# A change to a kernel

A Trainium2 kernel in Tile for eight cores. Each change is traced through the code before it is run; then its result is given, and at the end why.

## The reference

~~~python
import numpy as np
import jax
import jax.numpy as jnp
def _softmax(x, axis=-1):
    return jax.nn.softmax(x, axis=axis)
def _gelu(x):
    return jax.nn.gelu(x, approximate=True)
def _silu(x):
    return jax.nn.silu(x)
def _sigmoid(x):
    return jax.nn.sigmoid(x)
def _layernorm(x, axis=-1, eps=1e-05):
    m = jnp.mean(x, axis=axis, keepdims=True)
    v = jnp.var(x, axis=axis, keepdims=True)
    return (x - m) / jnp.sqrt(v + eps)
def _scatter_add(tgt, idx, src, axis=0):
    return tgt.at[idx].add(src)
def _segment_sum(src, seg, n):
    return jax.ops.segment_sum(src, seg, n)
kernel_name = 'mk_vit_tower_cls_d1_tok_img1024_r4_6f9102'
def setup_float32(seed: int=0):
    np.random.seed(seed)
    _w = jnp.asarray
    def _rec_inputs():
        import jax
        import jax.numpy as jnp
        _rk = jax.random.key(0)
        x = jax.random.uniform(jax.random.fold_in(_rk, 1), (16, 3, 256, 256), jnp.float32, 0.0, 1)
        cls_tok = 0.02 * jax.random.normal(jax.random.fold_in(_rk, 5), (1, 1, 256), jnp.float32)
        return (x, cls_tok)
    x, cls_tok = _rec_inputs()
    def _L0_tok_setup():
        import jax, jax.numpy as jnp
        import numpy as np
        _GRAY_W = (0.2989, 0.587, 0.114)
        key = jax.random.key(0)
        x = jax.random.uniform(key, (32, 3, 256, 256), dtype=jnp.float32)
        sx = jnp.array([[-3.0, 0.0, 3.0], [-10.0, 0.0, 10.0], [-3.0, 0.0, 3.0]], dtype=jnp.float32)
        scharr = jnp.stack([sx, sx.T])[:, None, :, :]
        return {'x': x, 'scharr': scharr}
    _L0_tok_all = _L0_tok_setup()
    _L0_tok_in = {k: v for k, v in _L0_tok_all.items() if k in ('scharr',)}
    del _L0_tok_all
    def _L0_attn_setup():
        import jax, jax.numpy as jnp
        import numpy as np
        KEY_DIM = 256
        SCALE = KEY_DIM ** (-0.5)
        key = jax.random.key(0)
        k1, k2, k3, k4 = jax.random.split(key, 4)
        B, S, E = (4, 512, 256)
        x = jax.random.normal(k1, (B, S, E), dtype=jnp.float32)
        WQ = jax.random.normal(k2, (KEY_DIM, E), dtype=jnp.float32) * E ** (-0.5)
        WK = jax.random.normal(k3, (KEY_DIM, E), dtype=jnp.float32) * E ** (-0.5)
        WV = jax.random.normal(k4, (KEY_DIM, E), dtype=jnp.float32) * E ** (-0.5)
        return {'x': x, 'WQ': WQ, 'WK': WK, 'WV': WV}
    _L0_attn_all = _L0_attn_setup()
    _L0_attn_in = {k: v for k, v in _L0_attn_all.items() if k in ('WQ', 'WK', 'WV')}
    del _L0_attn_all
    def _L0_ffn_setup():
        import jax, jax.numpy as jnp
        import numpy as np
        B, SEQ, DIM = (2, 1024, 256)
        E, S = (8, 128)
        HID = 4 * DIM
        SCALE = DIM ** 0.5
        def rmsnorm(x, gamma):
            n = jnp.linalg.norm(x, axis=-1, keepdims=True)
            return x / jnp.maximum(n, 1e-12) * SCALE * gamma
        key = jax.random.key(0)
        ks = jax.random.split(key, 4)
        w_init = lambda k, shape: jax.random.normal(k, shape, dtype=jnp.float32) * 0.02
        return {'x': jax.random.normal(ks[0], (B, SEQ, DIM), dtype=jnp.float32), 'norm_gamma': jnp.ones((DIM,), jnp.float32), 'slot_norm_gamma': jnp.ones((DIM,), jnp.float32), 'slot_embeds': jax.random.normal(ks[1], (E, S, DIM), dtype=jnp.float32), 'w1': w_init(ks[2], (E, DIM, HID)), 'b1': jnp.zeros((E, HID), jnp.float32), 'w2': w_init(ks[3], (E, HID, DIM)), 'b2': jnp.zeros((E, DIM), jnp.float32)}
    _L0_ffn_all = _L0_ffn_setup()
    _L0_ffn_in = {k: v for k, v in _L0_ffn_all.items() if k in ('norm_gamma', 'slot_norm_gamma', 'slot_embeds', 'w1', 'b1', 'w2', 'b2')}
    del _L0_ffn_all
    return {'x': x, 'cls_tok': cls_tok, 'L0_tok_scharr': _L0_tok_in['scharr'], 'L0_attn_WQ': _L0_attn_in['WQ'], 'L0_attn_WK': _L0_attn_in['WK'], 'L0_attn_WV': _L0_attn_in['WV'], 'L0_ffn_norm_gamma': _L0_ffn_in['norm_gamma'], 'L0_ffn_slot_norm_gamma': _L0_ffn_in['slot_norm_gamma'], 'L0_ffn_slot_embeds': _L0_ffn_in['slot_embeds'], 'L0_ffn_w1': _L0_ffn_in['w1'], 'L0_ffn_b1': _L0_ffn_in['b1'], 'L0_ffn_w2': _L0_ffn_in['w2'], 'L0_ffn_b2': _L0_ffn_in['b2']}
def reference_float32(x, cls_tok, L0_tok_scharr, L0_attn_WQ, L0_attn_WK, L0_attn_WV, L0_ffn_norm_gamma, L0_ffn_slot_norm_gamma, L0_ffn_slot_embeds, L0_ffn_w1, L0_ffn_b1, L0_ffn_w2, L0_ffn_b2):
    import jax
    import jax.numpy as jnp
    def _L0_tok_ref(x, scharr):
        import jax, jax.numpy as jnp
        import numpy as np
        _GRAY_W = (0.2989, 0.587, 0.114)
        w = jnp.asarray(_GRAY_W, dtype=x.dtype)
        gray = jnp.einsum('bchw,c->bhw', x, w)[:, None]
        edges = jax.lax.conv_general_dilated(gray, scharr, window_strides=(1, 1), padding='SAME', dimension_numbers=('NCHW', 'OIHW', 'NCHW'))
        abs_edges = jnp.sqrt(jnp.square(edges))
        edge = abs_edges.sum(axis=1) / 2
        return edge
    def _L0_attn_ref(x, WQ, WK, WV):
        import jax, jax.numpy as jnp
        import numpy as np
        KEY_DIM = 256
        SCALE = KEY_DIM ** (-0.5)
        q = jnp.einsum('bse,ke->bsk', x, WQ)
        k = jnp.einsum('bse,ke->bsk', x, WK)
        v = jnp.einsum('bse,ve->bsv', x, WV)
        scores = jnp.einsum('bsk,btk->bst', q, k) * SCALE
        masked = jnp.where(jnp.tril(scores) == 0, -jnp.inf, scores)
        attn = jax.nn.softmax(masked, axis=-1)
        return jnp.einsum('bst,btv->bsv', attn, v)
    def _L0_ffn_ref(x, norm_gamma, slot_norm_gamma, slot_embeds, w1, b1, w2, b2):
        import jax, jax.numpy as jnp
        import numpy as np
        B, SEQ, DIM = (2, 1024, 256)
        E, S = (8, 128)
        HID = 4 * DIM
        SCALE = DIM ** 0.5
        def rmsnorm(x, gamma):
            n = jnp.linalg.norm(x, axis=-1, keepdims=True)
            return x / jnp.maximum(n, 1e-12) * SCALE * gamma
        xn = rmsnorm(x, norm_gamma)
        sn = rmsnorm(slot_embeds, slot_norm_gamma)
        logits = jnp.einsum('bnd,esd->bnes', xn, sn)
        dispatch = jax.nn.softmax(logits, axis=1)
        b, n, e, s = logits.shape
        combine = jax.nn.softmax(logits.reshape(b, n, e * s), axis=-1)
        slots = jnp.einsum('bnd,bnes->besd', xn, dispatch)
        h = jnp.einsum('besd,edh->besh', slots, w1) + b1[None, :, None, :]
        h = jax.nn.gelu(h, approximate=False)
        eo = jnp.einsum('besh,ehd->besd', h, w2) + b2[None, :, None, :]
        eo = eo.reshape(b, e * s, DIM)
        out = jnp.einsum('bmd,bnm->bnd', eo, combine)
        return out
    h = _L0_tok_ref(x, L0_tok_scharr)
    h = jnp.concatenate([jnp.broadcast_to(cls_tok, (h.shape[0], 1, h.shape[2])), h], axis=1)
    h = h + _L0_attn_ref(_layernorm(h, axis=-1), L0_attn_WQ, L0_attn_WK, L0_attn_WV)
    h = h + _L0_ffn_ref(_layernorm(h, axis=-1), L0_ffn_norm_gamma, L0_ffn_slot_norm_gamma, L0_ffn_slot_embeds, L0_ffn_w1, L0_ffn_b1, L0_ffn_w2, L0_ffn_b2)
    return h
_drawn_inputs = setup_float32
def setup_float32(seed=0):
    import zlib
    import numpy as np
    out = dict(_drawn_inputs(seed))
    spreads = {'L0_ffn_norm_gamma': (1.0, 0.2),
     'L0_ffn_slot_norm_gamma': (1.0, 0.2),
     'L0_ffn_b1': (0.0, 0.658),
     'L0_ffn_b2': (0.0, 0.1)}
    factors = {}
    for name, (base, spread) in spreads.items():
        noise = np.random.default_rng([zlib.crc32(name.encode()), seed]).standard_normal(out[name].shape)
        drawn = base * np.exp(spread * noise) if base else spread * noise
        out[name] = jnp.asarray(drawn.astype(out[name].dtype))
    for name, factor in factors.items():
        out[name] = (out[name] * factor).astype(out[name].dtype)
    return out
def setup_inputs():
    return {k: jnp.asarray(v).astype(jnp.bfloat16) for k, v in setup_float32(0).items()}
def reference(**inputs):
    out = reference_float32(**{k: v.astype(jnp.float32) for k, v in inputs.items()})
    return jax.tree.map(lambda v: v.astype(jnp.bfloat16), out)
~~~

## The kernel

This version passes the check below. Parts that the changes do not touch are left out, as marked.

~~~python
import ml_dtypes
import numpy as np
from concourse import mybir
from concourse.libnrt import PhysicalAddress, get_dma_mask_from_physical, logical_to_physical_core_id
F32 = mybir.dt.float32
BF = mybir.dt.bfloat16
AF = mybir.ActivationFunctionType
OP = mybir.AluOpType
AX = mybir.AxisListType
BIG = 1e30
GS = 1.4308033765436718
def input_shard_spec():
# ... lines 13 to 30 left out
        o.fn, o.cost, o.func, o.bonus = fn, cost, func, bonus
# ... lines 32 to 112 left out
def kernel(tc, ins, outs):
    nc = tc.nc
    V, S, G, T = nc.vector, nc.scalar, nc.gpsimd, nc.tensor
# ... lines 116 to 121 left out
    with tc.sbuf_pool(name="big", bufs=1) as big, tc.psum_pool(name="ps", bufs=1) as psp:
        plan = Plan()
        names = iter(range(100000))
        def sb(shape, dt, name=None):
            return Buf(big, shape, dt, name or f"t{next(names)}")
        def rot(shape, dt, tag, slots):
            return Buf(big, shape, dt, f"{tag}_{next(names)}", tag, slots)
        def pa(shape, dt=F32):
            return Buf(psp, shape, dt, f"pa_{next(names)}", "a", 8)
        def E_(e):
            return {"V": V, "S": S, "G": G}[e]
        def mm(n, cols):
            return {"P": n * max(0.0235, cols * 0.000512) + 0.01}
        def act(cols, extra=0.0):
            return 0.09 + cols * 0.00083 + extra
        def copy(dst, dkey, dap, src, sap, cv, cs, bonus=0.0, w=None):
            def fn(e):
                if e == "V":
                    V.tensor_copy(out=dap(), in_=sap())
                else:
                    S.copy(out=dap(), in_=sap())
            c = {}
            if cv:
                c["V"] = cv
            if cs:
                c["S"] = cs
            plan(c, fn, r=[src], w=w or [(dst, dkey) if dkey is not None else dst], bonus=bonus)
        pos = [1.3]
        def load(buf, fn, kb, key=None):
            def go(e):
# ... lines 152 to 158 stand in the diff
        WQs, WKs, WVs = (rot([128, 2, 256], BF, "n1", 9) for n in ("WQs", "WKs", "WVs"))
        SE, rows, B2B = rot([128, 8, 256], BF, "xw2_", 1), sb([68, 128], BF, "rows"), sb([128, 2048], BF, "B2B")
        W1 = [rot([128, 2, 1024], BF, f"W1_{e}_", 1) for e in range(8)]
# ... lines 162 to 183 stand in the diff
            dma(out=rows[64:66, :], in_=ng_.rearrange("(a p) -> a p", p=128))
            dma(out=rows[66:68, :], in_=sg_.rearrange("(a p) -> a p", p=128))
        load(rows, load_rows, 60)
        for e in range(8):
            load(W1[e], lambda e=e: dma(out=W1[e][:], in_=w1[e].rearrange("(c p) h -> p c h", p=128)), 524)
            load(W2[e], lambda e=e: dma(out=W2[e][:], in_=w2[e].rearrange("(c p) d -> p c d", p=128)), 524)
        load(B2B, lambda: dma(out=B2B[:], in_=b2.rearrange("e d -> (e d)").partition_broadcast(128)), 524)
        ones, half, onef = sb([128, 128], BF, "ones"), sb([128, 8], F32, "half"), sb([128, 1], F32, "onef")
        gray = [sb([128, 2, 258], BF, f"gray{b}") for b in range(2)]
        plan({"V": 0.15}, lambda e: V.memset(ones[:], 1.0), w=[ones], bonus=900)
# ... lines 194 to 199 stand in the diff
        plan({"V": 0.06}, lambda e: V.memset(half[:], -0.5), w=[half], bonus=800)
        for b in range(2):
            plan({"V": 0.06}, lambda e, b=b: V.memset(gray[b][:, :, 0:1], 0.0), w=[(gray[b], "l")], bonus=700)
            plan({"V": 0.06}, lambda e, b=b: V.memset(gray[b][:, :, 257:258], 0.0), w=[(gray[b], "r")], bonus=700)
        plan({"V": 0.06}, lambda e: V.memset(onef[:], 1.0), w=[onef], bonus=700)
        warm = sb([1, 2], F32, "warm")
        plan({"S": 1.5}, lambda e: S.activation(out=warm[:], in_=half[0:1, 0:2], func=AF.Exp), r=[half], w=[warm], bonus=700)
        pwarm = pa([128, 4, 128])
        NW = 5
        for k in range(NW):
# ... lines 210 to 216 stand in the diff
            r0 = sb([n, k], F32)
            for q, src in enumerate(srcs):
                st = sb([n, 6], F32)
                plan({"V": 0.335}, lambda e, st=st, src=src: V.bn_stats(out=st[:], in_=src[0:n, :]), r=[src], w=[st], bonus=bonus)
                plan({"V": 0.075}, lambda e, st=st, q=q: V.bn_aggr(out=mv[:, q, :], in_=st[:]), r=[st], w=[(mv, q)], bonus=bonus)
            def guard(e):
                if rms:
# ... lines 224 to 230 stand in the diff
                                                               op0=OP.mult, op1=OP.mult), r=[mv, r], w=[nmr], bonus=bonus)
            for q, (src, dst) in enumerate(zip(srcs, dsts)):
                def normalize(e, q=q, src=src, dst=dst):
                    o, i_ = dst[0:n, :], src[0:n, :]
                    if e == "S":
                        S.activation(out=o, in_=i_, func=AF.Identity, scale=r[:, q:q + 1], bias=nmr[:, q:q + 1])
                    else:
                        E_(e).tensor_scalar(out=o, in0=i_, scalar1=r[:, q:q + 1], scalar2=nmr[:, q:q + 1], op0=OP.mult, op1=OP.add)
# ... lines 239 to 245 stand in the diff
            def go(e):
                for dc in range(2):
                    T.matmul(p[:, dc:dc + 1], src[:, dc * 128:(dc + 1) * 128], one(), start=True, stop=True)
            plan(mm(2, 1), go, r=[src, ones, onef], w=[p])
# ... lines 250 to 270 stand in the diff
                def go(e, c=c, ks=ks):
                    for k in ks:
                        T.matmul(pg[:], wd[:, k, :], X[b][:, c], start=k == 0, stop=k == 2)
                plan(mm(len(ks), 512), go, r=[(wd, c), (X[b], c)], w=[pg], bonus=3 - b)
            def gcopy(e):
                o, src = gray[b][:, :, 1:257], pg[:].rearrange("p (i w) -> p i w", i=2)
                if e == "V":
                    V.tensor_scalar(out=o, in0=src, scalar1=1.0 / GS, scalar2=None, op0=OP.mult)
                else:
# ... lines 280 to 306 stand in the diff
                        out=raw[:], in_=pe[:].rearrange("p f w -> p w f"), axis=AX.X, op=OP.add, apply_absolute_value=True),
                        r=[pe], w=[raw], bonus=2)
                else:
                    ab = rot([128, 2, 256], F32, "ab", 2)
                    plan({"S": 0.478}, lambda e, pe=pe, ab=ab: S.activation(out=ab[:], in_=pe[:], func=AF.Abs), r=[pe], w=[ab])
                    plan({"V": 0.331, "G": 0.623}, lambda e, raw=raw, ab=ab: E_(e).tensor_tensor(
                        out=raw[:], in0=ab[:, 0], in1=ab[:, 1], op=OP.add), r=[ab], w=[raw])
                edge[b, i], hn[b, i] = raw, sb([128, 256], BF)
            ln([edge[b, i] for i in range(2)], [hn[b, i] for i in range(2)], 128, False, bonus=2 - 2 * b)
        pA, A = pa([128, 2, 256]), sb([128, 2, 256], BF, "A")
        def proj(e):
            for ec in range(2):
                for kc in range(2):
                    T.matmul(pA[:, ec, :], WQs[:, kc, ec * 128:(ec + 1) * 128], WKs[:, kc, :], start=kc == 0, stop=kc == 1)
        plan(mm(4, 256), proj, r=[WQs, WKs], w=[pA])
        plan({"S": 0.52}, lambda e: S.activation(out=A[:], in_=pA[:], func=AF.Copy, scale=-1.0 / 16.0), r=[pA], w=[A])
        pwv, WVT = pa([128, 2, 256], BF), sb([128, 2, 256], BF, "WVT")
        def wvt(e):
            for vc in range(2):
                for ec in range(2):
                    T.transpose(pwv[:, ec, vc * 128:(vc + 1) * 128], WVs[:, vc, ec * 128:(ec + 1) * 128], ident[:])
        plan(mm(4, 128), wvt, r=[WVs, ident], w=[pwv])
        copy(WVT, None, lambda: WVT[:], pwv, lambda: pwv[:], 0.331, 0.478)
        clsf, hnc = sb([1, 256], F32, "clsf"), pad([128, 256], BF, "hnc")
        plan({"G": 0.336}, lambda e: G.tensor_copy(out=clsf[:], in_=clsr[:]), r=[clsr], w=[clsf])
# ... lines 332 to 334 left out
        Vc, h1c, yc = pad([128, 256], BF, "Vc"), pad([128, 256], F32, "h1c"), pad([128, 256], BF, "yc")
# ... lines 336 to 339 left out
        plan(mm(2, 256), vcls, r=[xTc, WVT], w=[pvc])
        copy(Vc, None, lambda: Vc[0:1, :], pvc, lambda: pvc[0:1, :], 0.331, 0.31)
        plan({"V": 0.335}, lambda e: V.tensor_add(out=h1c[0:1, :], in0=clsf[:], in1=pvc[0:1, :]), r=[clsf, pvc], w=[h1c])
# ... lines 343 to 347 left out
        plan({"V": 0.07}, lambda e: V.tensor_copy(out=yTf[:], in_=yTc[:]), r=[yTc], w=[yTf])
# ... lines 349 to 353 left out
        plan({"V": 0.135}, lambda e: V.tensor_copy(out=par[:], in_=prow[:, 0:68]), r=[prow], w=[par])
        plan({"V": 0.07}, lambda e: V.tensor_mul(out=gg[:], in0=par[:, 64:66], in1=par[:, 66:68]), r=[par], w=[gg])
        plan({"V": 0.07}, lambda e: V.tensor_mul(out=ycg[:], in0=yTf[:], in1=par[:, 64:66]), r=[par, yTf], w=[ycg])
        ssq, rs = sb([128, 8], F32, "ssq"), sb([128, 8], F32, "rs")
        SEn, snT = rot([128, 8, 256], BF, "xw3_", 1), sb([128, 2, 1024], BF, "snT")
        for j in range(8):
            junk = rot([128, 256], BF, "junk", 2)
            plan({"S": 0.405}, lambda e, j=j, junk=junk: S.activation(out=junk[:], in_=SE[:, j, :], func=AF.Square,
                                                                       accum_out=ssq[:, j:j + 1]), r=[SE], w=[junk, (ssq, j)])
        plan({"V": 0.07}, lambda e: V.tensor_scalar(out=ssq[:], in0=ssq[:], scalar1=1e-24, scalar2=1.0 / 256.0,
                                                    op0=OP.max, op1=OP.mult), w=[ssq])
        for j in range(0, 8, 4):
            plan({"G": 1.0}, lambda e, j=j: G.tensor_tensor(out=rs[:, j:j + 4], in0=ssq[:, j:j + 4], in1=half[:, 0:4], op=OP.pow),
                 r=[ssq, half], w=[(rs, j // 4)])
        for j in range(8):
            def scale(e, j=j):
# ... lines 370 to 388 left out
        def attention(b):
            bo = 1.5 - 1.5 * b
            pt, xT = pa([128, 2, 2, 128], BF), rot([128, 2, 257], BF, "n1", 9)
            for i in range(2):
                def tr(e, i=i):
                    for ec in range(2):
                        T.transpose(pt[:, ec, i, :], hn[b, i][:, ec * 128:(ec + 1) * 128], ident[:])
                plan(mm(2, 128), tr, r=[hn[b, i], ident], w=[pt], bonus=bo)
            copy(xT, "m", lambda: xT[:, :, 1:257].rearrange("p a (i n) -> p a i n", i=2), pt, lambda: pt[:], 0.331, 0.478, bo)
            plan({"G": 0.125}, lambda e: G.tensor_copy(out=xT[:, :, 0], in_=xTc[:]), r=[xTc], w=[(xT, "c")])
            ptt, tT = pa([128, 2, 256]), rot([128, 2, 256], BF, "n1", 9)
            def tmm(e):
                for e2 in range(2):
                    for ec in range(2):
                        T.matmul(ptt[:, e2, :], A[:, ec, e2 * 128:(e2 + 1) * 128], xT[:, ec, 1:257], start=ec == 0, stop=ec == 1)
            plan(mm(4, 256), tmm, r=[A, (xT, "m")], w=[ptt], bonus=bo)
            copy(tT, None, lambda: tT[:], ptt, lambda: ptt[:], 0.598, 0.478, bo)
            pv, Vv = pa([128, 2, 256]), rot([128, 2, 256], BF, "n1", 9)
            def vmm(e):
                for k in range(2):
                    for ec in range(2):
                        T.matmul(pv[:, k, :], xT[:, ec, 1 + k * 128:129 + k * 128], WVT[:, ec, :], start=ec == 0, stop=ec == 1)
            plan(mm(4, 256), vmm, r=[WVT, (xT, "m")], w=[pv], bonus=bo)
            copy(Vv, None, lambda: Vv[:], pv, lambda: pv[:], 0.598, 0.478, bo)
# ... lines 413 to 447 stand in the diff
                h1[b, i], y[b, i] = h, sb([128, 256], BF)
            ln([h1[b, i] for i in range(2)], [y[b, i] for i in range(2)], 128, True, bonus=bo)
            for i in range(2):
                def ytr(e, i=i):
                    for dc in range(2):
                        T.transpose(pyt[:, dc, i, :], y[b, i][:, dc * 128:(dc + 1) * 128], ident[:])
                plan(mm(2, 128), ytr, r=[y[b, i], ident], w=[pyt], bonus=bo)
            copy(yT[b], None, lambda: yT[b][:].rearrange("p a (i n) -> p a i n", i=2), pyt, lambda: pyt[:], 0.331, 0.478, bo)
        attention(0)
        attention(1)
        plc, lTc, nlTc = pa([128, 8]), sb([128, 8], F32, "lTc"), sb([128, 8], F32, "nlTc")
        def clog(e):
            for j in range(8):
                for dc in range(2):
                    T.matmul(plc[:, j:j + 1], snT[:, dc, j * 128:(j + 1) * 128], yTc[:, dc:dc + 1], start=dc == 0, stop=dc == 1)
        plan(mm(16, 1), clog, r=[snT, yTc], w=[plc])
        plan({"V": 0.07}, lambda e: V.tensor_copy(out=lTc[:], in_=plc[:]), r=[plc], w=[lTc])
        plan({"V": 0.07}, lambda e: V.tensor_scalar(out=nlTc[:], in0=lTc[:], scalar1=-1.0, scalar2=None, op0=OP.mult), r=[lTc], w=[nlTc])
        cm, pcm, ncb = sb([128, 1], BF), pa([128, 128]), sb([128, 1], F32)
        plan({"V": 0.07}, lambda e: V.reduce_max(out=cm[:], in_=lTc[:], axis=AX.X), r=[lTc], w=[cm])
        plan(mm(1, 128), lambda e: T.matmul(pcm[:], cm[:, 0:1].to_broadcast([128, 128]), ident[:], start=True, stop=True),
             r=[cm, ident], w=[pcm])
        plan({"V": 0.2}, lambda e: V.reduce_max(out=ncb[:], in_=pcm[:], axis=AX.X, negate=True), r=[pcm], w=[ncb])
# ... lines 471 to 474 left out
        plan({"V": 0.07}, lambda e: V.tensor_copy(out=Ecsb[:], in_=Ecs[:]), r=[Ecs], w=[Ecsb])
        plan(mm(1, 1), lambda e: T.matmul(pes[:], ones[:], Ecsb[:], start=True, stop=True), r=[ones, Ecsb], w=[pes])
        plan({"V": 0.07}, lambda e: V.reciprocal(out=rEc[:], in_=pes[:]), r=[pes], w=[rEc])
        plan({"V": 0.07}, lambda e: V.tensor_scalar(out=Ecn[:], in0=Ec[:], scalar1=rEc[:, 0:1], scalar2=None, op0=OP.mult),
             r=[Ec, rEc], w=[Ecn])
# ... lines 480 to 482 left out
        def dispatch(b):
# ... lines 484 to 487 left out
                plan({"G": 0.623, "V": 0.202}, lambda e, i=i: E_(e).tensor_tensor(out=yp[i][:], in0=y[b, i][:], in1=Ycb[:], op=OP.subtract),
                     r=[y[b, i], Ycb], w=[yp[i]], bonus=bo)
            pls, tree = [], []
            DT, ng, sd, dtc = rot([128, 8, 256], BF, "k4", 7), sb([128, 8], F32), sb([128, 8], F32), sb([128, 8], F32)
            for hf in range(2):
                J = slice(hf * 4, hf * 4 + 4)
                for q2 in range(2):
                    pl = pa([128, 2, 256])
                    pls.append(pl)
                    j0 = hf * 4 + q2 * 2
                    J2 = slice(j0, j0 + 2)
                    def lmm(e, pl=pl, j0=j0):
                        for q in range(2):
                            for dc in range(2):
                                T.matmul(pl[:, q, :], snT[:, dc, (j0 + q) * 128:(j0 + q + 1) * 128], yT[b][:, dc, :],
                                         start=q == 0 and dc == 0, stop=dc == 1, skip_group_check=True)
                    plan(mm(4, 256), lmm, r=[snT, yT[b], nlTc] + ([dg[b - 1]] if b else []), w=[pl], bonus=bo)
                    plan({"V": 0.6}, lambda e, pl=pl, J2=J2: V.reduce_max(out=ng[:, J2], in_=pl[:], axis=AX.X),
                         r=[pl], w=[(ng, j0)], bonus=bo)
                    plan({"V": 0.07}, lambda e, J2=J2: V.scalar_tensor_tensor(
                        out=ng[:, J2], in0=ng[:, J2], scalar=-1.0, in1=nlTc[:, J2], op0=OP.mult, op1=OP.min),
                        r=[nlTc], w=[(ng, j0)], bonus=bo)
                    tm = rot([128, 512], BF, "tm", 3)
                    if not tree:
                        copy(tm, None, lambda tm=tm: tm[:], pl, lambda pl=pl: pl[:].rearrange("p q t -> p (q t)"), 0.598, 0.478, bo)
                    else:
                        plan({"V": 0.598}, lambda e, pl=pl, tm=tm, prev=tree[-1]: V.tensor_tensor(
                            out=tm[:], in0=pl[:].rearrange("p q t -> p (q t)"), in1=prev[:], op=OP.max), r=[pl, tree[-1]], w=[tm], bonus=bo)
                    tree.append(tm)
                    for q in range(2):
                        plan({"S": 0.451}, lambda e, pl=pl, q=q, j=j0 + q: S.activation(
# ... lines 519 to 527 stand in the diff
                    def norm(e, j=j):
                        if e == "S":
                            S.activation(out=DT[:, j, :], in_=DT[:, j, :], func=AF.Copy, scale=sd[:, j:j + 1])
                        else:
                            E_(e).tensor_scalar(out=DT[:, j, :], in0=DT[:, j, :], scalar1=sd[:, j:j + 1], scalar2=1.0,
# ... lines 533 to 539 stand in the diff
                    T.transpose(ptm[:, i, :], tm2[:, i * 128:(i + 1) * 128], ident[:])
            plan(mm(2, 128), tmt, r=[tm2, ident], w=[ptm], bonus=bo)
            plan({"V": 0.34}, lambda e: V.reduce_max(out=nmx[:], in_=ptm[:], axis=AX.X, negate=True), r=[ptm], w=[nmx], bonus=bo)
            for i in range(2):
                plan({"V": 0.13, "G": 0.34}, lambda e, i=i: E_(e).tensor_scalar(
                    out=dg[b][:, i * 128:(i + 1) * 128], in0=ident[:], scalar1=nmx[:, i:i + 1], scalar2=1.0, op0=OP.mult, op1=OP.mult),
                    r=[nmx, ident], w=[(dg[b], i)], bonus=bo)
            for k, pl in enumerate(pls):
                plan(mm(1, 512), lambda e, pl=pl: T.matmul(pl[:], ones[:], dg[b][:].unsqueeze(1).to_broadcast([128, 2, 256]),
                                                           start=False, stop=True, skip_group_check=True),
                     r=[ones, dg[b]], w=[pl], bonus=bo)
                plan({"S": 0.478}, lambda e, pl=pl, k=k: S.activation(out=ET[b][:, 2 * k:2 * k + 2, :], in_=pl[:], func=AF.Exp),
                     r=[pl], w=[(ET[b], k)], func="exp", bonus=bo)
            D = {}
            for hf in range(2):
                for i in range(2):
                    p = pa([128, 512], BF)
                    def dtr(e, p=p, i=i, hf=hf):
                        for q in range(4):
                            T.transpose(p[:, q * 128:(q + 1) * 128], DT[:, hf * 4 + q, i * 128:(i + 1) * 128], ident[:])
                    plan(mm(4, 128), dtr, r=[(DT, hf * 4 + q) for q in range(4)] + [ident], w=[p], bonus=bo)
                    D[hf, i] = rot([128, 512], BF, "n1", 9)
                    copy(D[hf, i], None, lambda d=D[hf, i]: d[:], p, lambda p=p: p[:], 0.331, 0.478, bo)
                for dc in range(2):
# ... lines 564 to 568 left out
                    def sle(e, psl=psl, hf=hf, dc=dc):
# ... lines 570 to 573 left out
                        else:
                            S.activation(out=o, in_=psl[:], func=AF.Identity, scale=par[:, 64 + dc:65 + dc], bias=ycg[:, dc:dc + 1])
                    plan({"V": 0.719, "S": 0.664}, sle, r=[psl, yTf, par, ycg], w=[(slj, (b, dc, hf))], bonus=bo)
# ... lines 577 to 579 left out
        plan({"G": 0.1}, lambda e: G.memset(eo[:, :, :, 256:258], 1.0), w=[(eo, "ones")])
        def expert(x_, bs, bonus=0.0):
            n = 128 * len(bs)
            hT = rot([128, 8, 256], BF, "k4", 7)
            per = 2 if len(bs) == 2 else 4
            for g in range(8 // per):
                ph = pa([128, per, n])
                def upm(e, g=g, ph=ph):
                    for q in range(per):
                        hc = g * per + q
                        for dc in range(2):
                            T.matmul(ph[:, q, :], W1[x_][:, dc, hc * 128:(hc + 1) * 128],
                                     slj[:, dc, bs[0]:bs[-1] + 1, x_ * 128:(x_ + 1) * 128], start=dc == 0, stop=dc == 1)
                plan(mm(2 * per, n), upm, r=[W1[x_], (hT, "claim")] + [(slj, (b, dc, x_ // 4)) for b in bs for dc in range(2)],
                     w=[ph], bonus=bonus)
                if len(bs) == 1:
                    hb = rot([128, 4, 128], F32, "hb", 2)
                    k0 = x_ * 8 + g * 4
# ... lines 598 to 604 stand in the diff
                    hc = g * per + q
                    plan({"S": 0.358}, lambda e, ph=ph, q=q, hc=hc: S.activation(
                        out=hT[:, hc, 0:n], in_=ph[:, q, :], func=AF.Gelu, bias=par[:, x_ * 8 + hc:x_ * 8 + hc + 1]),
                        r=[ph, par], w=[(hT, hc)], func="gelu", bonus=bonus)
            for k, b in enumerate(bs):
                pe = pa([128, 256])
                def dnm(e, k=k, pe=pe):
                    for hc in range(8):
                        T.matmul(pe[:], hT[:, hc, k * 128:(k + 1) * 128], W2[x_][:, hc, :], start=hc == 0, stop=hc == 7)
                plan(mm(8, 256), dnm, r=[W2[x_], hT], w=[pe], bonus=bonus)
                plan({"V": 0.335}, lambda e, b=b, pe=pe: V.tensor_add(out=eo[:, x_, b, 0:256], in0=pe[:], in1=B2B[:, x_ * 256:(x_ + 1) * 256]),
                     r=[pe, B2B], w=[(eo, (x_, b))], bonus=bonus)
        mine = {(b, i): sb([128, 256 + 2 * i], BF, f"mine{b}{i}") for b in range(2) for i in range(2)}
        link = sb([1, 1], F32, "link")
        def combine(b):
            po = [pa([128, 257]) for _ in range(2)]
            pc = pa([128, 2])
            def part(i, lo, hi):
                def go(e):
                    for x_ in range(lo, hi):
                        T.matmul(po[i][:, 0:256 + (lo == 0)], ET[b][:, x_, i * 128:(i + 1) * 128], eo[:, x_, b, 0:256 + (lo == 0)],
                                 start=x_ == 0, stop=x_ == 7, skip_group_check=True)
# ... lines 627 to 643 left out
                plan({"V": 0.396}, lambda e, i=i, rc=rc: V.scalar_tensor_tensor(
                    out=mine[b, i][:, 0:256], in0=po[i][:, 0:256], scalar=rc[:, 0:1], in1=h1[b, i][:], op0=OP.mult, op1=OP.add),
                    r=[(po[i], "o"), rc, h1[b, i]], w=[(mine[b, i], "m")], bonus=200)
            plan(mm(14, 1), cls_part(0, 7), r=[Ecn] + [(eo, (x_, b)) for x_ in range(7)], w=[pc], bonus=190)
            plan(mm(2, 1), cls_part(7, 8), r=[Ecn, (eo, (7, b))], w=[pc], bonus=190)
            plan({"V": 0.07}, lambda e: V.tensor_add(out=mine[b, 1][:, 256:258], in0=pc[:], in1=h1cT[:]), r=[pc, h1cT],
                 w=[(mine[b, 1], "c")], bonus=190)
# ... lines 651 to 664 left out
        bis = [(0, 0), (0, 1), (1, 0), (1, 1)]
        ov = out.rearrange("(r b) t d -> b t r d", b=2)
        with tc.collective(replica_groups=[list(range(8))], shared_outs=[every[k][:] for k in bis], sems=4) as cc:
            for arm in tc.SwitchCoreId([mybir.EngineType.Pool, mybir.EngineType.SP, mybir.EngineType.PE, mybir.EngineType.DVE,
                                        mybir.EngineType.Activation]):
                rank = arm.logical % 8
                chip = [logical_to_physical_core_id(arm.logical - rank + r, arm.node_id_4, trn_type="TRN2") for r in range(8)]
                if rank:
                    mask = get_dma_mask_from_physical(chip[rank], chip[0])
                    root = PhysicalAddress.from_phys(chip[0], node_id=arm.node_id_4)
                    for n, k in enumerate(bis):
                        cc.remote_dma(every[k][:, rank, :], mine[k][:], remote_sem=cc.sems[n], pid=root.pnc,
                                      routing_id=root.rid, dma_engine_mask=mask)
                    continue
                cc.wait_entry_barrier(synchronizes=[])
# ... lines 680 to 686 stand in the diff
                    V.tensor_copy(out=every[b, 1][:, 0, 256:258], in_=mine[b, 1][:, 256:258])
                for b, i in bis:
                    nc.sync.dma_start(out=rows_of[b, i][:, 1:8], in_=every[b, i][:, 1:8, 0:256])
                    if i == 1:
                        pc = psp.tile([8, 2, 128], BF, tag="a0", name=f"pcls{b}_{int(arm)}")
                        for dc in range(2):
                            T.transpose(pc[:, dc, :], every[b, 1][:, :, 256 + dc], ident[:])
                        oc = big.tile([8, 256], BF, name=f"oc{b}_{int(arm)}", tag=f"oc{b}")
                        V.tensor_copy(out=oc[:], in_=pc[:].rearrange("r c p -> r (c p)"))
                        nc.scalar.dma_start(out=ov[b][0], in_=oc[:])
~~~

## The check

Each version is built for the chip and then run in the instruction-level simulator with its race detector on. The run must end, and the outputs must be finite and agree with the reference within bounds. A version can fail by a data race, a semaphore race, a deadlock, NaN or inf, wrong values, a read of memory that it has not written, or a refusal by the build. The simulator fills memory that was never written with NaN and refuses most reads of bytes that still belong to an earlier tile. Tile gives a tile its slot at its first write; tiles of one tag take their slots in the order in which the code first writes them, while other ready work may be reordered; a deadlock over slots is found when the kernel is built. The race detector takes semaphore waits and drains, with what follows from them, as order. Queue order serves between TensorE's matmuls and transposes, except in the row-tile case below; on another engine it does not order a compute instruction's write after an earlier compute instruction's read, whatever the distance. It also counts as data races, when nothing orders them, two engines on one PSUM bank and 32-partition quadrant, reads included; two matmuls from different row tiles of one tiling mode into one bank and quadrant; and two Pool instructions in which different Q7 cores both read or both write the same 16 partitions, the cores being counted from each operand's start partition. A wait on an engine's compute instruction covers its earlier compute instructions. Most reads of SBUF or PSUM bytes last written under another tensor's name are refused, padding included.

## Change 1, to the kernel above

~~~diff
--- before.py
+++ after.py
@@ -152,7 +152,7 @@
                 fn()
             plan({"D": kb / 330.0 + 0.03}, go, w=[(buf, key) if key is not None else buf], bonus=10000 - len(plan.ops))
         scb, I130, clsr = sb([128, 18], BF, "scb"), sb([128, 130], BF, "I130"), sb([1, 256], BF, "clsr")
-        maskt, wd = sb([128, 514], BF, "maskt"), sb([128, 3, 128], BF, "wd")
+        maskt, wd = sb([128, 128], BF, "maskt"), sb([128, 3, 128], BF, "wd")
         bf = ml_dtypes.bfloat16
         gw = [float(bf(w * GS)) for w in (0.2989, 0.587, 0.114)]
         X = [rot([128, 3, 2, 256], BF, f"xw{b}_", 1) for b in range(2)]
@@ -162,22 +162,32 @@
         W2 = [rot([128, 8, 256], BF, f"W2_{e}_", 1) for e in range(8)]
         W1[6].tag, W2[6].tag, W1[7].tag, W2[7].tag = "xw0_", "xw1_", "xw2_", "tb"
         row, tok = np.arange(128)[:, None], np.arange(128)[None, :]
-        mk = np.zeros((128, 2, 257))
-        for i in range(2):
-            mk[:, i, 1:129] = np.where(tok > row, BIG, 0.0)
-            mk[:, i, 129:257] = np.where(tok > row + i - 1, BIG, 0.0)
-        mask_table = nc.inline_tensor(mk.reshape(128, 514).astype(ml_dtypes.bfloat16))
+        mask_table = nc.inline_tensor(np.where(tok > row, BIG, 0.0).astype(bf))
+        sel = np.zeros((128, 3), np.float32)
+        for k in range(9):
+            sel[k, k // 3] = sel[32 + k, k // 3] = (0.2989, 0.587, 0.114)[k % 3]
+        sel_table = nc.inline_tensor(sel)
+        gsel, XH = sb([128, 3], F32, "gsel"), sb([128, 2, 2, 256], BF, "XH")
         dma = nc.sync.dma_start
         plan({"D": 1.15}, lambda e: None, bonus=20000)
         load(scb, lambda: dma(out=scb[:], in_=scharr.rearrange("f o a b -> (f o a b)").partition_broadcast(128)), 5)
         for b in range(2):
             for c in range(3):
-                load(X[b], lambda b=b, c=c: dma(out=X[b][:, c], in_=x[b, c].rearrange("(p i) w -> p i w", i=2)), 131, c)
+                load(X[b], lambda b=b, c=c: dma(out=X[b][:, c], in_=x[b, c].rearrange("(i p) w -> p i w", i=2)), 131, c)
+        load(gsel, lambda: dma(out=gsel[:], in_=sel_table[:]), 10)
+        def load_halo(dx):
+            n = 255 if dx != 1 else 256
+            for k in (0, 32):
+                for b in range(2):
+                    dma(out=XH[k + dx * 3:k + dx * 3 + 3, b, :, dx == 0:(dx == 0) + n],
+                        in_=x[b, :, 127:129, dx == 2:(dx == 2) + n])
+        for dx in range(3):
+            load(XH, lambda dx=dx: load_halo(dx), 60, dx)
         load(clsr, lambda: dma(out=clsr[:], in_=cls_tok[0]), 5)
         load(WVs, lambda: dma(out=WVs[:], in_=WV.rearrange("(c p) e -> p c e", p=128)), 131)
         load(WQs, lambda: dma(out=WQs[:], in_=WQ.rearrange("(c p) e -> p c e", p=128)), 131)
         load(WKs, lambda: dma(out=WKs[:], in_=WK.rearrange("(c p) e -> p c e", p=128)), 131)
-        load(maskt, lambda: dma(out=maskt[:], in_=mask_table[:]), 131)
+        load(maskt, lambda: dma(out=maskt[:], in_=mask_table[:]), 60)
         load(SE, lambda: dma(out=SE[:], in_=se.rearrange("e s d -> s e d")), 524)
         def load_rows():
             dma(out=rows[0:64, :], in_=b1.rearrange("e (h p) -> (e h) p", p=128))
@@ -194,6 +204,7 @@
         plan({"G": 0.2}, lambda e: G.memset(I130[:], 0.0), w=[I130], bonus=900)
         plan({"G": 0.35}, lambda e: G.affine_select(out=I130[:], in_=I130[:], compare_op=OP.not_equal, fill=1.0, base=1,
                                                    pattern=[[-1, 130]], channel_multiplier=1), w=[I130], bonus=900)
+        plan({"G": 0.8}, lambda e: G.memset(XH[:], 0.0), w=[XH], bonus=11000)
         for c in range(3):
             plan({"V": 0.13, "G": 0.3}, lambda e, c=c: E_(e).tensor_scalar(out=wd[:, c, :], in0=I130[:, 1:129], scalar1=gw[c], scalar2=1.0,
                                                                             op0=OP.mult, op1=OP.mult), r=[I130], w=[(wd, c)], bonus=600)
@@ -210,7 +221,7 @@
             def warmup(e):
                 for n in range(8):
                     T.matmul(pwarm[:, n % 4, :], ones[:], ones[:], start=True, stop=True)
-            plan({"P": 0.85}, warmup, r=[ones], w=[pwarm], bonus=500)
+            plan({"P": 0.52}, warmup, r=[ones], w=[pwarm], bonus=500)
         def ln(srcs, dsts, n, rms, eps=1e-5, bonus=0.0):
             k = len(srcs)
             mv, r, nmr = sb([n, k, 2], F32), sb([n, k], F32), sb([n, k], F32)
@@ -224,7 +235,7 @@
                     E_(e).tensor_scalar(out=r0[:], in0=mv[:, :, 1], scalar1=1e-5 * 1e-24 / 256.0, scalar2=None, op0=OP.max)
                 else:
                     E_(e).tensor_scalar(out=r0[:], in0=mv[:, :, 1], scalar1=eps, scalar2=None, op0=OP.add)
-            plan({"V": 0.07, "G": 0.14}, guard, r=[mv], w=[r0], bonus=bonus)
+            plan({"V": 0.07, "G": 0.175}, guard, r=[mv], w=[r0], bonus=bonus)
             plan({"G": 0.35 + 0.16 * k}, lambda e: G.tensor_tensor(out=r[:], in0=r0[:], in1=half[0:n, 0:k], op=OP.pow),
                  r=[r0, half], w=[r], bonus=bonus)
             plan({"V": 0.07}, lambda e: V.scalar_tensor_tensor(out=nmr[:], in0=mv[:, :, 0], scalar=-1.0, in1=r[:],
@@ -239,7 +250,7 @@
                 plan({"V": 0.323, "S": 0.493, "G": 0.527}, normalize, r=[src, nmr, r], w=[dst], bonus=bonus)
         def pad(shape, dt, name):
             t = sb(shape, dt, name)
-            plan({"G": 0.35}, lambda e: G.memset(t[:], 0.0), w=[t])
+            plan({"G": 0.24}, lambda e: G.memset(t[:], 0.0), w=[t])
             return t
         def col(dst, src, one):
             p = pa([128, 2])
@@ -250,21 +261,33 @@
             plan({"V": 0.07}, lambda e: V.tensor_copy(out=dst[:], in_=p[:]), r=[p], w=[dst])
         sc = sb([128, 18], F32, "sc")
         plan({"V": 0.08}, lambda e: V.tensor_scalar(out=sc[:], in0=scb[:], scalar1=0.5, scalar2=None, op0=OP.mult), r=[scb], w=[sc])
-        TB = rot([128, 3, 6, 130], BF, "tb", 1)
-        B2t, B3t, ident = sb([128, 6, 128], BF, "B2t"), sb([128, 6, 128], BF, "B3t"), sb([128, 128], BF, "ident")
-        for dy in (1, 2, 0):
-            for f in range(2):
-                for dx in range(3):
-                    def tb(e, dy=dy, f=f, dx=dx):
-                        q, k = f * 3 + dx, f * 9 + dy * 3 + dx
-                        if e == "S":
-                            S.activation(out=TB[:, dy, q, :], in_=I130[:], func=AF.Copy, scale=sc[:, k:k + 1])
-                        else:
-                            E_(e).tensor_scalar(out=TB[:, dy, q, :], in0=I130[:], scalar1=sc[:, k:k + 1], scalar2=1.0,
-                                                op0=OP.mult, op1=OP.mult)
-                    plan({"V": 0.165, "S": 0.295, "G": 0.34}, tb, r=[I130, sc], w=[(TB, (dy, f * 3 + dx))])
-        tbk = [[(TB, (dy, q)) for q in range(6)] for dy in range(3)]
+        TB, ident = rot([128, 6, 128], BF, "tb", 1), sb([128, 128], BF, "ident")
+        for q in range(6):
+            for n, dy in enumerate((1, 2, 0)):
+                def tb(e, q=q, n=n, dy=dy):
+                    k = (q // 3) * 9 + dy * 3 + q % 3
+                    if n:
+                        V.scalar_tensor_tensor(out=TB[:, q, :], in0=I130[:, dy:dy + 128], scalar=sc[:, k:k + 1], in1=TB[:, q, :],
+                                               op0=OP.mult, op1=OP.add)
+                    elif e == "S":
+                        S.activation(out=TB[:, q, :], in_=I130[:, dy:dy + 128], func=AF.Copy, scale=sc[:, k:k + 1])
+                    else:
+                        E_(e).tensor_scalar(out=TB[:, q, :], in0=I130[:, dy:dy + 128], scalar1=sc[:, k:k + 1], scalar2=1.0,
+                                            op0=OP.mult, op1=OP.mult)
+                plan({"V": 0.2} if n else {"V": 0.165, "S": 0.295, "G": 0.34}, tb, r=[I130, sc], w=[(TB, q)])
         plan({"G": 0.23}, lambda e: G.tensor_copy(out=ident[:], in_=I130[:, 1:129]), r=[I130], w=[ident])
+        HW, hp, h4, hb4, hd4 = (sb([128, 2, 2, 128], BF, "HW"), sb([128, 2, 2, 3], F32, "hp"), sb([128, 2, 2], F32, "h4"),
+                                sb([128, 2, 2], BF, "hb4"), sb([128, 2, 2], F32, "hd4"))
+        plan({"G": 0.5}, lambda e: G.memset(HW[:], 0.0), w=[HW])
+        plan({"V": 0.09, "G": 0.18}, lambda e: E_(e).tensor_tensor(
+            out=hp[:], in0=sc[:].rearrange("p (f a d) -> p f a d", f=2, a=3)[:, :, 0:3:2, :],
+            in1=gsel[:].unsqueeze(1).unsqueeze(1).to_broadcast([128, 2, 2, 3]), op=OP.mult), r=[sc, gsel], w=[hp])
+        plan({"V": 0.09}, lambda e: V.reduce_sum(out=h4[:], in_=hp[:], axis=AX.X), r=[hp], w=[h4])
+        plan({"V": 0.07, "G": 0.15}, lambda e: E_(e).tensor_copy(out=hb4[:], in_=h4[:]), r=[h4], w=[hb4])
+        plan({"V": 0.07, "G": 0.18}, lambda e: E_(e).tensor_tensor(out=hd4[:], in0=h4[:], in1=hb4[:], op=OP.subtract), r=[h4, hb4], w=[hd4])
+        for a, m in ((0, 0), (1, 127)):
+            plan({"V": 0.07, "G": 0.15}, lambda e, a=a, m=m: E_(e).tensor_copy(out=HW[0:32, :, a, m], in_=hb4[0:32, :, a]), r=[hb4], w=[HW])
+            plan({"V": 0.07, "G": 0.15}, lambda e, a=a, m=m: E_(e).tensor_copy(out=HW[32:64, :, a, m], in_=hd4[32:64, :, a]), r=[hd4], w=[HW])
         def gray_of(b):
             pg = pa([128, 512])
             for c, ks in ((0, (0,)), (1, (1,)), (2, (2,))):
@@ -280,27 +303,17 @@
                     S.activation(out=o, in_=src, func=AF.Copy, scale=1.0 / GS)
             plan({"V": 0.598, "S": 0.478}, gcopy, r=[pg], w=[(gray[b], "m")], bonus=3 - b)
         gray_of(0)
-        plan({"V": 0.47}, lambda e: V.tensor_add(out=B2t[:], in0=TB[:, 2, :, 1:129], in1=TB[:, 0, :, 0:128]),
-             r=tbk[2] + tbk[0], w=[B2t])
-        plan({"V": 0.47}, lambda e: V.tensor_add(out=B3t[:], in0=TB[:, 0, :, 1:129], in1=TB[:, 2, :, 2:130]),
-             r=tbk[2] + tbk[0], w=[B3t])
         gray_of(1)
-        def band(i, k, q):
-            if i == k:
-                return TB[:, 1, q, 1:129]
-            return B2t[:, q, :] if i == 0 else B3t[:, q, :]
         edge, hn = {}, {}
         for b in range(2):
             for i in range(2):
                 pe = pa([128, 2, 256])
-                for f, ks in ((0, (i,)), (0, (1 - i,)), (1, (i,)), (1, (1 - i,))):
-                    def conv(e, b=b, i=i, f=f, ks=ks, pe=pe):
-                        for k in ks:
-                            for dx in range(3):
-                                T.matmul(pe[:, f, :], band(i, k, f * 3 + dx), gray[b][:, k, dx:dx + 256],
-                                         start=k == i and dx == 0, stop=k != i and dx == 2)
-                    plan(mm(3 * len(ks), 256), conv, r=[gray[b]] + (tbk[1] if ks[0] == i else []) + ([(B2t, B3t)[i]] if 1 - i in ks else []),
-                         w=[pe], bonus=2 - 2 * b)
+                for f in range(2):
+                    def conv(e, b=b, i=i, f=f, pe=pe):
+                        for dx in range(3):
+                            T.matmul(pe[:, f, :], TB[:, f * 3 + dx, :], gray[b][:, i, dx:dx + 256], start=dx == 0, stop=False)
+                        T.matmul(pe[:, f, :], HW[:, f, 1 - i, :], XH[:, b, 1 - i, :], start=False, stop=True)
+                    plan(mm(4, 256), conv, r=[gray[b], XH, HW] + [(TB, f * 3 + dx) for dx in range(3)], w=[pe], bonus=2 - 2 * b)
                 raw = sb([128, 256], F32)
                 if b == 0:
                     plan({"V": 0.598}, lambda e, raw=raw, pe=pe: V.tensor_reduce(
@@ -413,35 +426,36 @@
             yT[b] = sb([128, 2, 256], BF)
             pyt = pa([128, 2, 2, 128], BF)
             for i in range(2):
-                psc = pa([128, 257])
-                def smm(e, i=i, psc=psc):
+                psc, W = pa([128, 257]), 129 + i * 128
+                def smm(e, i=i, psc=psc, W=W):
                     for ec in range(2):
-                        T.matmul(psc[:], tT[:, ec, i * 128:(i + 1) * 128], xT[:, ec, :], start=ec == 0, stop=False)
-                    T.matmul(psc[:], ident[:], maskt[:, i * 257:(i + 1) * 257], start=False, stop=True)
-                plan(mm(3, 257), smm, r=[tT, xT, maskt, ident], w=[psc], bonus=bo)
+                        T.matmul(psc[:, 0:W], tT[:, ec, i * 128:(i + 1) * 128], xT[:, ec, 0:W], start=ec == 0, stop=ec == 1,
+                                 skip_group_check=True)
+                    T.matmul(psc[:, W - 128:W], ident[:], maskt[:], start=False, stop=True, skip_group_check=True)
+                plan(mm(2, W + 64), smm, r=[tT, xT, maskt, ident], w=[psc], bonus=bo)
                 zm, ms = rot([128, 257], F32, "f1", 6), rot([128, 257], F32, "f1", 6)
                 nm, P, sp, rp = sb([128, 1], F32), sb([128, 257], BF), sb([128, 1], F32), sb([128, 1], F32)
-                plan({"V": 0.332}, lambda e, zm=zm, psc=psc: V.tensor_scalar(
-                    out=zm[:], in0=psc[:], scalar1=0.0, scalar2=BIG, op0=OP.is_equal, op1=OP.mult), r=[psc], w=[zm], bonus=bo)
-                plan({"V": 0.345}, lambda e, zm=zm, psc=psc, ms=ms, nm=nm: V.tensor_tensor_reduce(
-                    out=ms[:], in0=psc[:], in1=zm[:], scale=1.0, scalar=3e38, op0=OP.add, op1=OP.min, accum_out=nm[:]),
+                plan({"V": 0.2 + 0.132 * i}, lambda e, zm=zm, psc=psc, W=W: V.tensor_scalar(
+                    out=zm[:, 0:W], in0=psc[:, 0:W], scalar1=0.0, scalar2=BIG, op0=OP.is_equal, op1=OP.mult), r=[psc], w=[zm], bonus=bo)
+                plan({"V": 0.212 + 0.133 * i}, lambda e, zm=zm, psc=psc, ms=ms, nm=nm, W=W: V.tensor_tensor_reduce(
+                    out=ms[:, 0:W], in0=psc[:, 0:W], in1=zm[:, 0:W], scale=1.0, scalar=3e38, op0=OP.add, op1=OP.min, accum_out=nm[:]),
                     r=[psc, zm], w=[ms, nm], bonus=bo)
-                plan({"S": 0.5}, lambda e, P=P, ms=ms, nm=nm, sp=sp: S.activation(
-                    out=P[:], in_=ms[:], func=AF.Exp, bias=nm[:, 0:1], scale=-1.0, accum_out=sp[:]),
+                plan({"S": 0.393 + 0.107 * i}, lambda e, P=P, ms=ms, nm=nm, sp=sp, W=W: S.activation(
+                    out=P[:, 0:W], in_=ms[:, 0:W], func=AF.Exp, bias=nm[:, 0:1], scale=-1.0, accum_out=sp[:]),
                     r=[ms, nm], w=[P, sp], func="exp", bonus=bo)
                 plan({"V": 0.075}, lambda e, rp=rp, sp=sp: V.reciprocal(out=rp[:], in_=sp[:]), r=[sp], w=[rp], bonus=bo)
-                pp, PT = pa([128, 3, 128], BF), sb([128, 3, 128], BF)
-                def ptr(e, P=P, pp=pp):
-                    for k, lo in enumerate((1, 129, 0)):
+                pp, PT = pa([128, 2 + i, 128], BF), sb([128, 2 + i, 128], BF)
+                def ptr(e, P=P, pp=pp, i=i):
+                    for k, lo in enumerate((1, 129, 0) if i else (1, 0)):
                         T.transpose(pp[:, k, :], P[:, lo:lo + 128], ident[:])
-                plan(mm(3, 128), ptr, r=[P, ident], w=[pp], bonus=bo)
-                copy(PT, None, lambda PT=PT: PT[:], pp, lambda pp=pp: pp[:], 0.267, 0.37, bo)
+                plan(mm(2 + i, 128), ptr, r=[P, ident], w=[pp], bonus=bo)
+                copy(PT, None, lambda PT=PT: PT[:], pp, lambda pp=pp: pp[:], 0.2 + 0.067 * i, 0.264 + 0.106 * i, bo)
                 po, h = pa([128, 256]), sb([128, 256], F32)
-                def avm(e, po=po, PT=PT):
-                    for k in range(2):
+                def avm(e, po=po, PT=PT, i=i):
+                    for k in range(i + 1):
                         T.matmul(po[:], PT[:, k, :], Vv[:, k, :], start=k == 0, stop=False)
-                    T.matmul(po[:], PT[:, 2, :], Vc[:], start=False, stop=True)
-                plan(mm(3, 256), avm, r=[PT, Vv, Vc], w=[po], bonus=bo)
+                    T.matmul(po[:], PT[:, i + 1, :], Vc[:], start=False, stop=True)
+                plan(mm(2 + i, 256), avm, r=[PT, Vv, Vc], w=[po], bonus=bo)
                 plan({"V": 0.396}, lambda e, h=h, po=po, rp=rp, i=i: V.scalar_tensor_tensor(
                     out=h[:], in0=po[:], scalar=rp[:, 0:1], in1=edge[b, i][:], op0=OP.mult, op1=OP.add),
                     r=[po, rp, edge[b, i]], w=[h], bonus=bo)
@@ -519,9 +533,9 @@
                             out=DT[:, j, :], in_=pl[:, q, :], func=AF.Exp, bias=ng[:, j:j + 1], accum_out=sd[:, j:j + 1]),
                             r=[pl, (ng, j0)], w=[(DT, j0 + q), (sd, j0 + q)], func="exp", bonus=bo)
                 ngk, sdk = [(ng, hf * 4), (ng, hf * 4 + 2)], [(sd, hf * 4 + q) for q in range(4)]
-                plan({"V": 0.07, "G": 0.14}, lambda e, J=J: E_(e).tensor_add(out=dtc[:, J], in0=lTc[:, J], in1=ng[:, J]), r=ngk + [lTc], w=[(dtc, hf)], bonus=bo)
+                plan({"V": 0.07, "G": 0.175}, lambda e, J=J: E_(e).tensor_add(out=dtc[:, J], in0=lTc[:, J], in1=ng[:, J]), r=ngk + [lTc], w=[(dtc, hf)], bonus=bo)
                 plan({"S": 0.097}, lambda e, J=J: S.activation(out=dtc[:, J], in_=dtc[:, J], func=AF.Exp), w=[(dtc, hf)], func="exp", bonus=bo)
-                plan({"V": 0.07, "G": 0.14}, lambda e, J=J: E_(e).tensor_add(out=sd[:, J], in0=sd[:, J], in1=dtc[:, J]), r=[(dtc, hf)], w=sdk, bonus=bo)
+                plan({"V": 0.07, "G": 0.175}, lambda e, J=J: E_(e).tensor_add(out=sd[:, J], in0=sd[:, J], in1=dtc[:, J]), r=[(dtc, hf)], w=sdk, bonus=bo)
                 plan({"V": 0.07}, lambda e, J=J: V.reciprocal(out=sd[:, J], in_=sd[:, J]), w=sdk, bonus=bo)
                 for q in range(4):
                     j = hf * 4 + q
@@ -533,7 +547,7 @@
                                                 op0=OP.mult, op1=OP.mult)
                     plan({"G": 0.445, "V": 0.196, "S": 0.4}, norm, r=[(sd, j)], w=[(DT, j)], bonus=bo)
             tm2, ptm, nmx = sb([128, 256], BF), pa([128, 2, 128], BF), sb([128, 2], F32)
-            plan({"V": 0.202, "G": 0.623}, lambda e: E_(e).tensor_tensor(out=tm2[:], in0=tree[-1][:, 0:256], in1=tree[-1][:, 256:512], op=OP.max),
+            plan({"V": 0.202}, lambda e: V.tensor_tensor(out=tm2[:], in0=tree[-1][:, 0:256], in1=tree[-1][:, 256:512], op=OP.max),
                  r=[tree[-1]], w=[tm2], bonus=bo)
             def tmt(e):
                 for i in range(2):
@@ -598,7 +612,7 @@
                     plan({"V": 0.602}, lambda e, ph=ph, hb=hb, k0=k0: V.tensor_tensor(
                         out=hb[:], in0=ph[:], in1=par[:, k0:k0 + 4].unsqueeze(2).to_broadcast([128, 4, 128]), op=OP.add),
                         r=[ph, par], w=[hb], bonus=bonus)
-                    plan({"S": 0.520}, lambda e, hb=hb, g=g: S.activation(
+                    plan({"S": 0.457}, lambda e, hb=hb, g=g: S.activation(
                         out=hT[:, g * 4:g * 4 + 4, 0:128], in_=hb[:], func=AF.Gelu), r=[hb], w=[(hT, g)], func="gelu", bonus=bonus)
                     continue
                 for q in range(per):
@@ -680,7 +694,7 @@
                 total = sum(bin(get_dma_mask_from_physical(c, chip[0])).count("1") for c in chip[1:])
                 for n, (b, i) in enumerate(bis):
                     cc.wait_inc(cc.sems[n], total, acquire=[every[b, i][:]])
-                rows_of = {(b, i): ov[b][1:257].rearrange("(p i) r d -> i p r d", i=2)[i] for b, i in bis}
+                rows_of = {(b, i): ov[b][1:257].rearrange("(i p) r d -> i p r d", i=2)[i] for b, i in bis}
                 for b, i in bis:
                     nc.scalar.dma_start(out=rows_of[b, i][:, 0], in_=mine[b, i][:, 0:256])
                 for b in range(2):
~~~

### Trace

1. The hunks in order.
 - Tables and loads: `maskt` shrinks to [128, 128].
 - The mask table is one triangle. New `sel_table`, `gsel`, `XH` [128, 2, 2, 256] BF. X rows go from "(p i)" to "(i p)". Six halo `dma` pairs fill XH under keys 0, 1, 2.
 - A Pool memset of the whole of XH with `bonus=11000`, planned after I130's set-up.
 - Cost numbers only: warmup, guard, pad.
 - TB becomes [128, 6, 128] in tag "tb"; `B2t`/`B3t` go; `HW`, `hp`, `h4`, `hb4`, `hd4` arrive.
 - conv: three band matmuls and one halo matmul per f, in one bank of `pe`.
 - Attention: widths W = 129 or 257, two or three transposes.
 - `dtc`/`sd` costs; `tm2` on V only; Gelu cost; output rows "(i p)".

2. Bands. I130 has `base=1`, `channel_multiplier=1`, pattern -1: the fill falls where p - col + 1 = 0, so I130[p, p+1] = 1. `I130[:, dy:dy + 128]` at column m has its one at p = m + dy - 1, the input row that tap dy needs for output row m. The first write is dy=1 and the next two add dy=2 and dy=0 with `in1=TB[:, q, :]`. The three diagonals are disjoint, so the bf16 sums do not round. k for q=0, dy=1 is 3; for q=5, dy=0 it is 9+0+2 = 11. Both are right. All three ops carry `w=[(TB, q)]`, so they stay in call order.

3. Halo indices. For output half i=0, row 127 needs image row 128 with dy=2. conv takes `HW[:, f, 1, :]` and `XH[:, b, 1, :]`; `x[b, :, 127:129]` puts row 128 at index 1, and the copies set a=1 at m=127, where `[:, :, 0:3:2, :]` makes a=1 mean dy=2. For i=1, index 0 is row 127, a=0 is dy=0, m=0. Both agree.
 Columns: dx=0 writes XH columns 1:256 from x columns 0:255; dx=1 writes 0:256 from 0:256; dx=2 writes 0:255 from 1:256. These are shifts by dx-1, with column 0 of dx=0 and column 255 of dx=2 left to the memset.
 Partitions: k + dx*3 + c, and `sel[k, k // 3]` holds the weight of k % 3, so partition 5 is dx=1, c=2. Partitions 32 to 40 repeat the pixels for the rounding remainder `hd4`. The scale fits: `sc` carries 0.5, and gray is divided by GS after gw was multiplied by it.

4. Order of XH's writers. In call order the writers are
 `load(XH, lambda dx=dx: load_halo(dx), 60, dx)` for dx = 0, 1, 2, each becoming `w=[(buf, key)]`, and later
 `plan({"G": 0.8}, lambda e: G.memset(XH[:], 0.0), w=[XH], bonus=11000)`.
 The zeroing is thus planned after the data. Question: does the larger bonus (11000 against `10000 - len(plan.ops)`) move it in front? The body of Plan is left out, so its rule has to come from a printed pattern that depends on it.

5. Such a pattern exists with exactly this shape. Each Square activation has `w=[junk, (ssq, j)]` on S, and the following V op rewrites `ssq[:]` in place with only `w=[ssq]` and no `r`. In the passing kernel that V op must come after all eight keyed writes, or it would read unwritten bytes. So a whole-buffer write is held behind earlier keyed writes of the same buffer. The same holds for `V.reciprocal(out=sd[:, J], ...)` with `w=sdk` only, and for affine_select after memset on I130 at equal bonus.
 A bonus can choose among ready ops; it cannot make an op ready. The memset therefore becomes ready only after the three loads have been planned.

6. Consequence followed by hand. The loads put rows 127 and 128 of each of two images into partitions 0-8 and 32-40. Then Pool writes 0.0 over all 128 partitions × 2048 bytes. Tile orders memset after the DMAs by its write-after-write tracking, so no race arises. conv lists `XH` in `r` and follows the memset, so it reads written zeros under the right name. `T.matmul(pe[:, f, :], HW[:, f, 1 - i, :], XH[:, b, 1 - i, :], start=False, stop=True)` adds zero for every b, i, f.
 Image row 127 lacks its dy=2 tap and row 128 its dy=0 tap. For the f=1 filter, the missing taps have magnitudes 3, 10, 3, halved, on gray near 0.5: about 4 missing from a difference that should nearly cancel. Two of 256 edge rows per image are off by amounts as large as the values themselves. `edge` enters h1 as the residual (`in1=edge[b, i][:]`), and h1 enters `mine`, so the error reaches the output directly, finite.

7. conv's PSUM bank. `pe` is 2 × 256 fp32 = 2 KiB, one bank. f=0 ends with `stop=True` before f=1's dx=0 `start=True`; both have `w=[pe]`, so f=1 begins after f=0's last add. The Trainium skill's PSUM page says the first-matmul flag clears the bits of the whole bank but not data; f=0 adds nothing later, so its sums stand.

8. New operands. `HW[32:64]`, `hb4[0:32]` and `hd4[32:64]` start at quadrant edges, and every two-input op reads both inputs from partition 0. G touches SBUF only. HW is memset whole before the four copies with `w=[HW]`, so its other partitions are zero. gsel is read after its load through `r=[sc, gsel]`. The DMA shapes are [3, 2, n] on both sides. Nothing is refused here.

9. Attention at i=0: W=129, matmul columns 0:129, mask onto `psc[:, 1:129]`. zm, ms and P cover 0:129; `(1, 0)` transposes P[:, 1:129] and P[:, 0:128], all written. PT has 2 blocks; k=0 meets Vv, index 1 meets Vc. At i=1: W=257, mask onto 129:257, all keys of the first half visible, blocks at 1, 129, 0, with Vc at index 2. With "(i p)" rows this is the causal mask. The mask matmul has no start, and both earlier matmuls set the bits of its columns, so it adds.

10. Output rows and space. `"(i p) r d -> i p r d"` matches the new X layout. XH and HW add 3072 bytes per partition, `B2t`/`B3t` free 3072, `maskt` frees 772, and the small tensors stay near 100. Growth is none.

11. Weighing. Layout, bands, halo weights and attention come out consistent. The one fault is the zeroing of XH after its loads, certain on every schedule if the whole-after-keyed rule read from `ssq` holds for loads too. It ends as finite wrong rows at the seam of each image, not a race. The remaining doubt is the unprinted Plan body. The forecast is wrong values.

Verdict before the run: it gives wrong values (chance of passing: 13 in 100).

### Result

The version gave wrong values.

~~~text
AssertionError: relative error 9.862957e-02 > 2e-2
assert 0.09862957201426635 < 0.02
~~~

## Trying a fix

Steps 4 to 6 found it: `G.memset(XH[:], 0.0)` is planned after the three `load(XH, ...)` calls. Roughly 3 of error on 2 of 256 rows, against edge values near 2.7, gives about 0.1; the message has 9.862957e-02 against 2e-2.

~~~diff
--- before.py
+++ after.py
@@ -175,4 +175,5 @@
             for c in range(3):
                 load(X[b], lambda b=b, c=c: dma(out=X[b][:, c], in_=x[b, c].rearrange("(i p) w -> p i w", i=2)), 131, c)
+        plan({"G": 0.8}, lambda e: G.memset(XH[:], 0.0), w=[XH], bonus=11000)
         load(gsel, lambda: dma(out=gsel[:], in_=sel_table[:]), 10)
         def load_halo(dx):
@@ -205,5 +206,4 @@
         plan({"G": 0.35}, lambda e: G.affine_select(out=I130[:], in_=I130[:], compare_op=OP.not_equal, fill=1.0, base=1,
                                                    pattern=[[-1, 130]], channel_multiplier=1), w=[I130], bonus=900)
-        plan({"G": 0.8}, lambda e: G.memset(XH[:], 0.0), w=[XH], bonus=11000)
         for c in range(3):
             plan({"V": 0.13, "G": 0.3}, lambda e, c=c: E_(e).tensor_scalar(out=wd[:, c, :], in0=I130[:, 1:129], scalar1=gw[c], scalar2=1.0,
~~~

With the memset planned before the loads, its whole-buffer write comes first and the keyed DMA writes wait for it. The seam rows then keep their pixels, and the unwritten columns and partitions still hold zero. `XH` has its own buffer, so space does not change. The left-out Plan body likely treats a keyed write after a whole one in call order. A fault hidden in the halo weights remains possible, though steps 3 and 8 hold on recount. Chance of passing: 90 in 100.

The patched version passed the check.

The run confirms that with the fill planned before the loads the values pass in the simulator; the patched version was not run on a chip. The patch cures the fault and keeps the halo scheme. The loads of `XH` now have to wait for Pool's fill, as overlapping bytes require. The "Roughly 3" and "near 2.7" of the cause are estimates that no run printed, and the forecast guessed at the left-out Plan body.

## Why change 1 failed

The rule is that where a fill and a load name the same bytes, the later planned one decides what they hold. A larger bonus evidently does not lift a whole-buffer write over keyed writes planned earlier. The failing result and the repair together show this: the repair moves only that line and keeps its bonus. Before the change there was no halo buffer; the bands `B2t` and `B3t` took the neighbouring rows straight from `gray`.

A chip would be harmed as well: the generated program itself puts the fill after the DMAs, so the halo is zero there too (not run).

The trace in hindsight. The forecast was right. Step 5 decided it: the `ssq` pattern shows a whole write held behind earlier keyed writes. All its ops have the same bonus, so that a larger bonus does not lift such a write is shown only by the result and the repair. Step 5 is wrong that the same holds for `V.reciprocal(out=sd[:, J], ...)`: `sdk` lists four keys of `sd`, so that is a keyed write behind keyed writes and says nothing of a whole write. Its last example shows no more of this: the memset and the affine_select both have `w=[I130]`, so that is a whole write behind a whole write, with no keyed write in front. Steps 4 and 5 rested on the left-out body of `Plan`; the result and the one-line move settle that doubt for this buffer. The number in step 6, "about 4 missing" for the f=1 filter, holds: the missing taps 3, 10, 3 halved sum to 8, which times gray near 0.5 (0.9999 times a mean of 0.5) is about 4.0. Steps 2, 3, 8, 9 and 10 are settled in the simulator, within the check's bounds, by the patched version, which keeps those lines.

To carry over. When a buffer is zeroed and then partly loaded under a planner that tracks writes by buffer and key, check that the zero fill is planned before the keyed loads; a larger bonus does not put it in front.
